# A change to a kernel

A Trainium2 kernel in raw Bass. Each change is traced through the code before it is run; then its result is given, and at the end why.

## The inputs

From the reference program:

~~~python
kernel_name = 'mk_sandwich_d1_jaxref_r4_2db92d'
_drawn_inputs = setup_inputs
def setup_inputs(seed: int=0):
    np.random.seed(seed)
    _w = jnp.asarray
    def _L0_attn_setup():
        import jax, jax.numpy as jnp
        import numpy as np
        DIM = 256
        EPS = 1e-05
        def _layernorm(x, w, b):
            mu = jnp.mean(x, axis=-1, keepdims=True)
            var = jnp.mean(jnp.square(x - mu), axis=-1, keepdims=True)
            return (x - mu) * jax.lax.rsqrt(var + EPS) * w + b
        key = jax.random.key(seed)
        ks = jax.random.split(key, 7)
        C = DIM
        x = jax.random.normal(ks[0], (4, 1024, C), dtype=jnp.float32)
        norm_w = jnp.ones((C,), dtype=jnp.float32)
        norm_b = jnp.zeros((C,), dtype=jnp.float32)
        s = 1.0 / np.sqrt(C)
        qkv_w = jax.random.uniform(ks[1], (3 * C, C), dtype=jnp.float32, minval=-s, maxval=s)
        qkv_b = jax.random.uniform(ks[2], (3 * C,), dtype=jnp.float32, minval=-s, maxval=s)
        proj_w = jax.random.uniform(ks[3], (C, C), dtype=jnp.float32, minval=-s, maxval=s)
        proj_b = jax.random.uniform(ks[4], (C,), dtype=jnp.float32, minval=-s, maxval=s)
        return {'x': x, 'norm_w': norm_w, 'norm_b': norm_b, 'qkv_w': qkv_w, 'qkv_b': qkv_b, 'proj_w': proj_w, 'proj_b': proj_b}
    _L0_attn_in = _L0_attn_setup()
    def _L0_ffn_setup():
        import jax, jax.numpy as jnp
        import numpy as np
        B, M, D = (4, 512, 256)
        N, P = (64, 32)
        key = jax.random.key(seed)
        k1, k2, k3, k4 = jax.random.split(key, 4)
        x = jax.random.normal(k1, (B, M, D), dtype=jnp.float32)
        phi = jax.random.normal(k2, (D, N, P), dtype=jnp.float32) * (1.0 / np.sqrt(D))
        W = jax.random.normal(k3, (N, D, D), dtype=jnp.float32) * (1.0 / np.sqrt(D))
        b = jax.random.normal(k4, (N, D), dtype=jnp.float32) * 0.01
        return {'x': x, 'phi': phi, 'W': W, 'b': b}
    _L0_ffn_in = _L0_ffn_setup()
    _d = {'L0_attn_x': _L0_attn_in['x'], 'L0_attn_norm_w': _L0_attn_in['norm_w'], 'L0_attn_norm_b': _L0_attn_in['norm_b'], 'L0_attn_qkv_w': _L0_attn_in['qkv_w'], 'L0_attn_qkv_b': _L0_attn_in['qkv_b'], 'L0_attn_proj_w': _L0_attn_in['proj_w'], 'L0_attn_proj_b': _L0_attn_in['proj_b'], 'L0_ffn_phi': _L0_ffn_in['phi'], 'L0_ffn_W': _L0_ffn_in['W'], 'L0_ffn_b': _L0_ffn_in['b']}
    _x0 = _d['L0_attn_x']
    _d['L0_attn_x'] = jax.random.normal(jax.random.fold_in(jax.random.key(seed), 1), (2, 2048, 256), dtype=_x0.dtype)
    del _x0
    return _d
def setup_inputs(seed=0):
    import zlib
    import numpy as np
    out = dict(_drawn_inputs(seed))
    spreads = {'L0_attn_norm_w': (1.0, 0.2), 'L0_attn_norm_b': (0.0, 0.1)}
    factors = {'L0_attn_proj_b': 8.0, 'L0_ffn_b': 8.0}
    for name, (base, spread) in spreads.items():
        noise = np.random.default_rng([zlib.crc32(name.encode()), seed]).standard_normal(out[name].shape)
        drawn = base * np.exp(spread * noise) if base else spread * noise
        out[name] = jnp.asarray(drawn.astype(out[name].dtype))
    for name, factor in factors.items():
        out[name] = (out[name] * factor).astype(out[name].dtype)
    return out
~~~

## The kernel

This version passes the check below. Parts that the changes do not touch are left out, as marked.

~~~python
import math
from contextlib import ExitStack
import concourse.bass as bass
from concourse import mybir
F32 = mybir.dt.float32
F16 = mybir.dt.float16
I32 = mybir.dt.int32
ALU = mybir.AluOpType
ACT = mybir.ActivationFunctionType
AX_X = mybir.AxisListType.X
AX_XY = mybir.AxisListType.XY
P = 128
# ... lines 13 to 31 left out
class Count:
    def __init__(self, eng, sem):
        self.eng, self.sem, self.base, self.n = eng, sem, 0, 0
    def add(self, ins):
        ins.then_inc(self.sem, 1)
        self.n += 1
        return ins
    def wait(self):
        self.eng.wait_ge(self.sem, self.base + self.n)
    def wait_apart(self):
        wait_apart(self.eng, self.sem, self.base + self.n)
    def enter(self, i, per):
        self.outer = (self.base, self.n, per)
        self.base, self.n = self.base + self.n + i * per, 0
    def leave(self, turns):
        base, n, per = self.outer
        assert self.n == per, (self.n, per)
        self.base, self.n = base + n + turns * per, 0
def build(nc, x, norm_w, norm_b, qkv_w, qkv_b, proj_wT, proj_b, phi, ffn_w, ffn_bT, out):
    B, T, C = x.shape
    N, D, _ = ffn_w.shape
    NP = phi.shape[1] * phi.shape[2]
    Q = phi.shape[2]
    NJ = T // P
# ... lines 56 to 58 left out
    NT = NP // P
# ... lines 60 to 72 left out
    with ExitStack() as ctx:
# ... lines 74 to 86 left out
        r_y = sb("r_y", [P, B * NT * C])
# ... lines 88 to 101 left out
        yf = r_y[:, :].rearrange("p (b t c) -> p b t c", b=B, t=NT)
        yl0 = r_y[:, :].bitcast(F16).rearrange("p (b t h c) -> p b t h c", b=B, t=NT, h=2)[:, :, :, 0, :]
        yh0 = r_1[:, 4096:6160].bitcast(F16).rearrange("p (b t c) -> p b t c", b=B, t=NT // 2)
        yhl1 = r_xn[:, 4096:8208].bitcast(F16).rearrange("p (t b c) -> p b t c", b=B, t=NT // 2)
        def yh(b, t):
            return yh0[:, b, t, 0:C + 1] if t < NT // 2 else yhl1[:, b, t - NT // 2, 0:C + 1]
        def yl(b, t):
            return yl0[:, b, t] if t < NT // 2 else yhl1[:, b, t - NT // 2, YC:YC + C]
# ... lines 110 to 143 left out
        eT1 = r_xn[:, 2048:4096].bitcast(F16).rearrange("p (h t m) -> p h t m", h=2, t=NT)
# ... lines 145 to 149 left out
        eT0 = a.take(2048, F16).rearrange("p (h t m) -> p h t m", h=2, t=NT)
# ... lines 151 to 170 left out
        wmx, wtop, bmx = sm.take(NT // 2 + 1), sm.take(1), sm.take(1)
# ... lines 172 to 176 left out
        ymx = sm.take(NT)
# ... lines 178 to 183 left out
        mvC = sm.take(4).rearrange("p (w s) -> p w s", w=2)
        tl = sm.take(16).rearrange("p (w s) -> p w s", w=2)
        te = sm.take(6).rearrange("p (w s) -> p w s", w=2)
# ... lines 187 to 189 left out
        psM = ctx.enter_context(nc.psum_tensor("psM", [P, 2048], F32))
        bk = [psM[:, i * 512:(i + 1) * 512] for i in range(4)]
# ... lines 192 to 197 left out
        dve_own, pool_own = sem("dve_own"), sem("pool_own")
# ... lines 199 to 232 left out
        stats_read = sem("stats_read")
        last_ready = sem("last_ready")
        l_done, m1_ready, m0_ready = sem("l_done"), sem("m1_ready"), sem("m0_ready")
# ... lines 236 to 241 left out
        eh_ready, el_ready = [sem(f"eh_ready{b}") for b in range(B)], [sem(f"el_ready{b}") for b in range(B)]
# ... lines 243 to 245 left out
        eps_ready, var_ready, fin_ready = sem("eps_ready"), sem("var_ready"), sem("fin_ready")
# ... lines 247 to 259 left out
        H_BANKS = [bk[0], bk[1], psL_[0], psL_[1], psL_[2], psL_[3], bk[2], bk[3], bk[0], bk[1], psL_[0], psL_[1], psL_[2], bk[2], bk[2], bk[2]]
        H_AFTER = [0, 0, 0, 0, 0, 0, 0, 0, 2, 4, 6, 8, 10, 14, 28, 30]
        base = E1[:, 0:512].rearrange("p (w c) -> p w c", w=2)
        last_fo = E1[:, 512:1024].rearrange("p (w c) -> p w c", w=2)
        last_u = E1[:, 1024:1536].rearrange("p (w c) -> p w c", w=2)
        FOLD = [bk[w][:, 288:288 + EP * GJ] for w in range(2)]
        X1_AT = {0: 0, 2: 1, 4: 2, 6: 3, 8: 4, 10: 5, 11: 6, 12: 7}
        X1_AFTER = [0, 1, 0, 3, 2, 5, 6, 4]
        X1_BANK = [bk[3 - j // 4 % 2].bitcast(F16) for j in X1_AT]
        block = ctx.enter_context(nc.Block())
        @block.sync
        def _(sp):
# ... lines 272 to 298 left out
            sp.dma_start(Wx, w_v[NT - 1]).then_inc(W2_loaded, 16)
            for w in range(2):
                sp.dma_start(byx[:, w], b_v[NT - 2 + w]).then_inc(b23_loaded, 16)
            def load_d(j):
                sp.dma_start(dB, d_dram[bass.ds(j, 1)].rearrange("j p g m -> p (j g m)")).then_inc(dB_loaded, 16)
            def block_io(nb, last):
                for j in range(NJ):
                    store_d(nb, j)
                    if last and j == 9:
# ... lines 308 to 315 left out
                    if j % 4 == 3 and not last:
                        sp.wait_ge(W_max, (nb - 1) * TB + (q + 1))
                        sp.dma_start(Wx, w_v[bass.ds((nb - 1) * TB + (q + NT // 2 - 1), 1)].rearrange(
# ... lines 319 to 323 left out
            with sp.Fori(1, NB - 1) as nb:
# ... lines 325 to 327 left out
            sp.dma_start(Wz, w_v[NT - 1]).then_inc(W3_loaded, 16)
# ... lines 329 to 350 left out
            with sp.Fori(3, NJ) as j:
# ... lines 352 to 357 left out
            for b in (1, 0):
                sp.wait_ge(last_ready, 2 - b)
                sp.dma_start(out_v[:, b, NJ - 1, :], last_fo[:, 1 - b, :]).then_inc(out_stored[1 - b], 16)
# ... lines 361 to 363 left out
        def _(pool):
# ... lines 365 to 372 left out
            own.wait()
            nc.gpsimd.affine_select(out=ident[:, :], in_=ident[:, :], compare_op=ALU.not_equal, fill=1.0,
                                    base=0, pattern=[[-1, P]], channel_multiplier=1).then_inc(pool_const, 1)
# ... lines 376 to 378 left out
            def fold_weights():
                own.add(nc.gpsimd.memset(w_fold[:, :], 0.0))
                own.add(nc.gpsimd.memset(fmask, 0.0))
                own.wait()
                for q in range(EP):
                    own.add(nc.gpsimd.affine_select(out=w_fold[:, :].rearrange("p (q r) -> p q r", q=EP),
                                                    in_=w_fold[:, :].rearrange("p (q r) -> p q r", q=EP),
                                                    compare_op=ALU.not_equal, fill=1.0, base=-Q * q,
                                                    pattern=[[0, EP], [-1, Q]], channel_multiplier=1))
                    own.wait()
                    own.add(nc.gpsimd.memset(fmask[q * Q:(q + 1) * Q, q, :], 1.0))
                    own.wait()
# ... lines 391 to 394 left out
            def x_terms(g):
# ... lines 396 to 401 left out
                own.add(nc.gpsimd.tensor_scalar(e2, mvx[:, b, tn, 1], 1.0 + EPS, EPS * EPS, ALU.mult, ALU.add))
                own.wait()
                own.add(rsqrt(r1[:, b, tn], e2))
                own.add(nc.gpsimd.tensor_scalar(nm, mvx[:, b, tn, 0], -1.0, 0.0, ALU.mult, ALU.add))
                own.wait()
                nc.gpsimd.tensor_tensor(n1[:, b, tn], nm, r1[:, b, tn], ALU.mult).then_inc(n1_ready, 1)
            def residual_terms(b):
# ... lines 409 to 411 left out
                own.add(nc.gpsimd.tensor_scalar(e1, mvx[:, b, :, 1], EPS, 1.0, ALU.add, ALU.mult))
                own.add(nc.gpsimd.tensor_scalar(nm, mvx[:, b, :, 0], -1.0, 0.0, ALU.mult, ALU.add))
                own.wait()
                own.add(rsqrt(r0[:, b], e1))
                own.wait()
                nc.gpsimd.tensor_tensor(n0[:, b], nm, r0[:, b], ALU.mult).then_inc(r0_ready, 1)
# ... lines 418 to 422 left out
            nc.gpsimd.tensor_scalar(ident16, ident, 1.0, 0.0, ALU.mult, ALU.add).then_inc(ident16_ready, 1)
            fold_weights()
            def y_terms(b, p):
# ... lines 426 to 431 left out
                own.add(nc.gpsimd.tensor_scalar(e, ssq[:, b, t2], 1.0 / C, EPS, ALU.mult, ALU.add))
                own.wait()
                rsqrt(ry[:, b, t2], e).then_inc(ry_ready, 1)
            def x3_terms(b, p):
# ... lines 436 to 442 left out
                own.add(nc.gpsimd.tensor_scalar(e, mv2[:, b, t2, 1], EPS, X_SCALE ** -2, ALU.add, ALU.mult))
                own.add(nc.gpsimd.tensor_scalar(nm, mv2[:, b, t2, 0], -1.0, 0.0, ALU.mult, ALU.add))
                own.wait()
                own.add(rsqrt(r3[:, b, t2], e))
                own.wait()
                nc.gpsimd.tensor_tensor(n3[:, b, t2], nm, r3[:, b, t2], ALU.mult).then_inc(r3_ready, 1)
            def x3_lo(b, p):
                t2 = slice(2 * p, 2 * p + 2)
                pool.wait_ge(x3h_ready, X_AT[b, p] + 1)
                nc.gpsimd.tensor_tensor(x3n[:, b, t2, 1, :], xy[:, b, t2, :], x3n[:, b, t2, 0, :],
                                        ALU.subtract).then_inc(x3l_ready, 1)
# ... lines 454 to 462 left out
            own.add(nc.gpsimd.tensor_tensor(ny.rearrange("p (b j) -> p b j", b=B), n0, ry, ALU.mult))
# ... lines 464 to 467 left out
            def lo_second(j):
                pool.wait_ge(eh_ready[0], 2 * j + 2)
                nc.gpsimd.tensor_tensor(eT0[:, 1, 8:16, :].rearrange("p t m -> p (t m)"), ET0[:, 1024:2048],
                                        eT0[:, 0, 8:16, :].rearrange("p t m -> p (t m)"), ALU.subtract).then_inc(el_pool, 1)
            def mean(b, seq):
                t = tl[:, 1 - b, :]
                wait_apart(pool, u_copied, seq + 1)
                nc.gpsimd.tensor_scalar(t[:, 2:3], t[:, 0:1], -1.0 / C, 0.0, ALU.mult, ALU.add).then_inc(mean_ready, 1)
            def finish(b, j, seq, n):
                w = 1 - b
                t = tl[:, w, :]
                wait_apart(pool, usq_ready, seq + 3)
                own.add(nc.gpsimd.tensor_scalar(t[:, 4:5], t[:, 3:4], 1.0 / C, t[:, 1:2], ALU.mult, ALU.add))
                own.wait()
                own.add(rsqrt(t[:, 5:6], t[:, 4:5]))
                own.wait()
                own.add(nc.gpsimd.tensor_tensor(t[:, 6:7], t[:, 5:6], t[:, 2:3], ALU.mult))
                own.wait()
                own.add(nc.gpsimd.tensor_tensor(t[:, 7:8], ny[:, bass.ds(j + b * NJ, 1)], t[:, 6:7], ALU.add))
                own.wait_apart()
                own.add(nc.gpsimd.tensor_scalar(fz[:, w, :], u[:, w, :], t[:, 5:6], t[:, 7:8], ALU.mult, ALU.add))
                own.wait()
                wait_apart(pool, out_stored[w], 16 * n + 16)
                nc.gpsimd.tensor_tensor(fo[:, w, :], fz[:, w, :],
                                        xres[:, b, bass.ds(j, 1), :].rearrange("p j c -> p (j c)"),
                                        ALU.add).then_inc(fin_ready, 1)
            def last_rsqrt(b):
                w = 1 - b
                pool.wait_ge(eps_ready, w + 1)
                pool.wait_ge(var_ready, w + 1)
# ... lines 498 to 503 stand in the diff
                finish(1, j, 2 * j, j)
                mean(0, 2 * j + 1)
            with pool.Fori(0, NJ - 2) as j:
                own.enter(j, 10)
                comb_pool(j)
# ... lines 509 to 515 stand in the diff
        @block.scalar
        def _(act):
            act.dma_start(pb_rows[Q - 1:Q], proj_b.rearrange("(o c) -> o c", o=1)).then_inc(rows_loaded, 16)
            act.dma_start(bT[:, :, :], ffn_bT.rearrange("(k p) n -> p k n", p=P)).then_inc(rows_loaded, 16)
            act.sem_inc(d_copied, 2)
            act.sem_inc(ysum_ready, 2)
            def copy(o, i, scale=1.0):
                return nc.scalar.activation(o, i, ACT.Copy, scale=scale)
            def bias_rows():
                act.wait_ge(brow_done, 1)
                copy(b_rows, bk[1][0:N, 0:C]).then_inc(brow_ready, 1)
                act.wait_ge(brow_ready, 1)
                act.dma_start(b_dram, b_rows.unsqueeze(1).broadcast_to([N, Q, C])).then_inc(b_stored, 16)
            def xhat(t):
                b, j = t // NJ, t % NJ
                act.wait_ge(n1_ready, GROUP_OF[b, j] + 1)
                if t >= 4:
                    act.wait_ge(xh_used, t - 3)
                nc.scalar.activation(xbuf[:, t % 4, 0:C - 1], xres[:, b, j, 0:C - 1], ACT.Identity,
                                     bias=n1[:, b, j:j + 1], scale=r1[:, b, j:j + 1]).then_inc(xh_ready, 1)
            def xT_copy(p):
                b, j = 2 * p // NJ, 2 * p % NJ
                act.wait_ge(xh_used, 2 * p + 2)
                copy(xx[:, 1 - b, j:j + 2], bk[2 + p % 2][:, :].rearrange("p (j c) -> p j c", j=2)).then_inc(xT_evac, 1)
            def weights_copy():
                act.wait_ge(wprod_done, 1)
                copy(G, bk[0][:, :].rearrange("p (k c) -> p k c", k=K)).then_inc(wprod_evac, 1)
                act.wait_ge(wprod_done, 2)
                copy(U, bk[1][:, :].rearrange("p (k c) -> p k c", k=K)).then_inc(wprod_evac, 1)
            def S_copy(b):
# ... lines 546 to 580 left out
            def xd_hi(p):
                act.wait_ge(xd_turned, p + 1)
                copy(xxT[:, 1, 2 * p:2 * p + 2, 0].rearrange("p j k t -> p j (k t)"),
                     bk[3][:, :].rearrange("p (j c) -> p j c", j=2)).then_inc(xdh_ready, 1)
# ... lines 585 to 587 left out
            def tanh(nb, j):
                act.wait_ge(d_done, nb * NJ + (j + 1))
                act.wait_ge(s_split, nb * NJ + (j + 1))
                nc.scalar.activation(tF[:, j % 2, :], bk[j % 2][:, :], ACT.Tanh, scale=khalf).then_inc(t_ready, 1)
            def d_copy(nb, j):
                act.wait_ge(d_stored[j % 2], nb * (32 * NJ) + (64 * (j // 2) + 16))
                copy(dS[:, j % 2, :], bk[j % 2][:, :]).then_inc(d_copied, 1)
            def token_sums_copy():
                act.wait_ge(xs_done, 1)
                for b in range(B):
                    copy(xsum[:, b], bk[2 + b][:, :]).then_inc(xs_copied, 1)
            def half_sums_copy():
                act.wait_ge(xhalf_done, 1)
                copy(xhalf, bk[2][:, 0:K * B]).then_inc(xhalf_ready, 1)
# ... lines 602 to 651 left out
            def block_act(nb, last):
                for j in range(NJ):
                    tanh(nb, j)
                    d_copy(nb, j)
                    if j % 4 == 2 and not last:
# ... lines 657 to 659 left out
                    if last and j - 2 in X1_AT:
                        x1_copy(X1_AT[j - 2])
                    if last and j in (5, 7, 9, 11):
                        y_hi((j - 5) // 2)
                if last:
                    y_hi(4)
                    y_hi(5)
            with act.Fori(1, NB - 1) as nb:
# ... lines 668 to 680 left out
            def expo(b, j, g):
                c = slice(512 * g, 512 * g + 512)
                src = logits_at(j) if b else E0
                w = 1 - b
                if b:
                    act.wait_ge(l_added, 4 * j + g + 1)
                nc.scalar.activation(E[b][:, c], src[:, c], ACT.Exp, bias=ebias[:, w, g:g + 1],
                                     scale=kap[:, 0:1]).then_inc(E_ready[b], 1)
            def exps(b, j, first):
                if b and not first:
                    act.wait_ge(ET_ready[1], 2 * j)
                act.wait_ge(m1_ready if b else m0_ready, j + 1)
                for g in range(GJ):
                    expo(b, j, g)
            def his(b, j):
                if b:
                    act.wait_ge(comb_done, 2 * j - 1)
                else:
                    act.wait_ge(comb_done, 2 * j)
                hi(b, j, 0)
                hi(b, j, 1)
            def eps_square(b, z, done):
                nc.scalar.activation(tl[:, 1 - b, 1:2], z, ACT.Square, scale=epsc).then_inc(done, 1)
            def u_copy(b, seq):
                w = 1 - b
                act.wait_ge(comb_done, seq + 1)
                act.wait_ge(fin_ready, seq + 1)
                nc.scalar.activation(u[:, w, :], bk[3 - b][:, 0:C], ACT.Copy, accum_out=tl[:, w, 0:1])
                eps_square(b, bk[3 - b][:, C:C + 1], u_copied)
            def u_square(b, seq):
                w = 1 - b
                act.wait_ge(mean_ready, seq + 1)
# ... lines 713 to 718 stand in the diff
                exps(0, j, False)
                his(1, j)
                u_square(1, 2 * j - 2)
                u_copy(0, 2 * j - 1)
                his(0, j)
                u_square(0, 2 * j - 1)
            slots_out_act(1)
            slots_out_act(3)
            exps(1, 0, True)
            act.wait_ge(m0_ready, 1)
            for g in range(GJ):
                expo(0, 0, g)
            y_hi(6)
            hi(1, 0, 0)
            hi(1, 0, 1)
            y_hi(7)
# ... lines 735 to 742 stand in the diff
        @block.vector
        def _(dve):
            own = Count(dve, dve_own)
            V = nc.vector
            dve.sem_inc(s_split, 2)
            dve.sem_inc(slots_evac, 4)
            dve.sem_inc(usq_ready, 2)
            dve.sem_inc(y_out, 2)
            for i in range(2):
                dve.sem_inc(d_stored[i], 16)
                dve.sem_inc(out_stored[i], 16)
            V.memset(xbuf[:, :, C - 1:C], 1.0).then_inc(ones_ready, 1)
            def stats(g):
                b, j, n = X_GROUPS[g]
                dve.wait_ge(x_loaded[g], 16)
                if g >= 2:
                    dve.wait_ge(stats_x, g - 1)
                for i in range(n):
                    own.add(V.bn_stats(stat[:, g % 2, i, :], xres[:, b, j + i, :]))
                own.wait()
                for i in range(n):
                    ins = V.bn_aggr(mvx[:, b, j + i, :], stat[:, g % 2, i, :])
                ins.then_inc(stats_x, 1)
            def bias_columns():
                for s in range(KS):
                    own.add(V.tensor_tensor_reduce(junk[:, s, :], w_raw[:, s, :], bbc, 1.0, 0.0, ALU.mult, ALU.add,
                                                   bcol[:, s:s + 1]))
            def weight_scale():
                dve.wait_ge(par_loaded, 16 * N_PAR)
                own.add(V.tensor_tensor(w_aug, w_raw, wbc.unsqueeze(1).broadcast_to([P, KS, C]), ALU.mult))
            def centre_projection():
                own.add(V.tensor_reduce(wm, wpT, AX_X, ALU.add))
                own.wait()
                own.add(V.tensor_scalar(wm, wm, 1.0 / C, None, ALU.mult))
                own.wait()
                V.tensor_tensor(wpT, wpT, wm.unsqueeze(2).broadcast_to([P, K, C]), ALU.subtract).then_inc(wprime_ready, 1)
            def proj_bias():
# ... lines 780 to 782 left out
                own.wait()
                own.add(V.tensor_scalar(pbm[P - Q:P, 1:2], pbm[P - Q:P, 0:1], 1.0 / C, None, ALU.mult))
                own.wait()
                own.add(V.tensor_scalar(pb_rows, pb_rows, pbm[P - Q:P, 1:2], None, ALU.subtract))
# ... lines 787 to 789 left out
            def primed_weights():
                own.wait()
                own.add(V.tensor_tensor(w_aug[:, :, 0:C - 1], w_aug[:, :, 0:C - 1],
                                        w_aug[:, :, C - 1:C].broadcast_to([P, KS, C - 1]), ALU.subtract))
                own.wait()
# ... lines 795 to 810 left out
            def pow2_scale(i, top, least, done):
                c = slice(i, i + 1)
                own.add(V.tensor_scalar(gm[:, c], top, least, None, ALU.max))
                own.wait()
                own.add(V.tensor_scalar(gm[:, c].bitcast(I32), gm[:, c].bitcast(I32), 0x7F800000, None, ALU.bitwise_and))
                own.wait()
                own.add(V.tensor_scalar(isg[:, c], gm[:, c], 2.0 ** -TOP_EXP, None, ALU.mult))
                own.wait()
# ... lines 819 to 824 left out
            V.tensor_reduce(gm[0:1, 0:1], bk[0][0:1, 0:P], AX_X, ALU.max).then_inc(phi_top, 1)
            dve.wait_ge(phi_spread, 1)
            pow2_scale(0, bk[0][:, C:C + 1], 2.0 ** -100, phi_scale)
            dve.wait_ge(phi_scale, 1)
            own.add(V.tensor_scalar(kap[:, 0:1], isg[:, 0:1], 1.0 / X_SCALE, None, ALU.mult))
            own.add(V.tensor_scalar(kap[:, 1:2], isg[:, 0:1], -1.0 / X_SCALE, None, ALU.mult))
            own.add(V.tensor_scalar(khalf, isg[:, 0:1], 0.5 / X_SCALE, None, ALU.mult))
# ... lines 832 to 834 left out
            for k in range(K):
                for src, c in phi_quadrants(k):
                    own.add(V.tensor_scalar(phs[:, 0, k, c].rearrange("p (t c) -> p t c", c=Q), src, sg[:, 0:1], None, ALU.mult))
            own.wait()
            for k in range(K):
                for src, c in phi_quadrants(k):
                    ins = V.scalar_tensor_tensor(phs[:, 1, k, c].rearrange("p (t c) -> p t c", c=Q), src, sg[:, 0:1],
                                                 phs[:, 0, k, c].rearrange("p (t c) -> p t c", c=Q), ALU.mult, ALU.subtract)
            ins.then_inc(phi_split, 1)
            def add_x(b, p):
# ... lines 845 to 849 left out
                for t in range(2):
                    V.scalar_tensor_tensor(xy[:, b, 2 * p + t, :], xres[:, b, 2 * p + t, :], r0[:, b, 2 * p + t:2 * p + t + 1],
                                           bank[:, t], ALU.mult, ALU.add).then_inc(y_added, 1)
            def split(nb, j):
                dve.wait_ge(t_ready, nb * NJ + (j + 1))
                dve.wait_ge(slots_used, nb * NJ + (j + 1))
                own.add(V.tensor_scalar(thl[:, j % 2, 0], tF[:, j % 2], S_SCALE, None, ALU.mult))
                own.wait()
                V.scalar_tensor_tensor(thl[:, j % 2, 1], tF[:, j % 2], S_SCALE, thl[:, j % 2, 0],
                                       ALU.mult, ALU.subtract).then_inc(s_split, 1)
            def residual(b, p):
                dve.wait_ge(ry_ready, Y_AT[b, p] + 1)
                for t in (2 * p, 2 * p + 1):
                    own.add(V.scalar_tensor_tensor(xres[:, b, t, :], xy[:, b, t, :], ry[:, b, t:t + 1],
                                                   xres[:, b, t, :], ALU.mult, ALU.add))
            def stats_x2(b, p):
                i = X_AT[b, p]
                own.wait()
# ... lines 868 to 871 left out
                own.wait()
# ... lines 873 to 875 left out
            def xd_diff(p):
# ... lines 877 to 880 left out
                V.tensor_tensor(xd[:, o2], xy[:, 0, t2, :], xy[:, 1, t2, :], ALU.subtract).then_inc(xd_ready, 1)
            def xd_lo(p):
                dve.wait_ge(xdh_ready, p + 1)
                V.tensor_tensor(xxT[:, 1, 2 * p:2 * p + 2, 1].rearrange("p j k t -> p j (k t)"),
                                bk[3][:, :].rearrange("p (j c) -> p j c", j=2),
                                xxT[:, 1, 2 * p:2 * p + 2, 0].rearrange("p j k t -> p j (k t)"),
                                ALU.subtract).then_inc(xdl_ready, 1)
# ... lines 888 to 901 left out
            def block_dve(nb, last):
                for j in range(1, NJ):
                    split(nb, j)
                    if j % 4 == 2:
                        y_bias((nb - 1) * TB + j // 4, j // 4, bk[2 + j // 4 % 2], by[:, j // 4 % 2],
                               b_loaded[j // 4 % 2], (nb - 1) * (8 * TB) + (16 * (j // 8) + 16))
                    if j % 4 == 1 and not last:
                        weight_max((nb - 1) * TB + j // 4)
                    if last and j == 1:
                        weight_max((NB - 2) * TB)
                        top_of()
                    if last and j == 4:
                        top_scale(bk[3][:, 0:EP])
                    if last and j in (6, 8, 10, 12):
                        y_lo((j - 6) // 2)
                if not last:
# ... lines 918 to 923 left out
            def top_of():
                dve.wait_ge(ysum_ready, 2 + NT // 2)
                own.add(V.tensor_reduce(pm[:, 1:2], ymx[:, 0:NT // 2], AX_X, ALU.max))
                dve.wait_ge(W_max, NT // 2 + 1)
                own.add(V.tensor_reduce(wtop, wmx, AX_X, ALU.max))
                own.wait()
                own.add(V.tensor_tensor(pm[:, 1:2], pm[:, 1:2], bmx, ALU.max))
                own.wait()
                own.add(V.scalar_tensor_tensor(pm[:, 1:2], wtop, float(T * C), pm[:, 1:2], ALU.mult, ALU.max))
                own.wait()
                own.add(V.transpose(topT, pm[:, 1:2].broadcast_to([P, Q])))
                own.wait()
                own.add(V.tensor_reduce(top4[:, EP:EP + 1], topT, AX_X, ALU.max))
                own.wait()
                V.tensor_scalar(top4[:, 0:EP], fmask[:, :, 0], top4[:, EP:EP + 1], None, ALU.mult).then_inc(top_masked, 1)
            def top_scale(folded):
                dve.wait_ge(top_folded, 1)
                own.add(V.tensor_reduce(top4[:, EP:EP + 1], folded, AX_X, ALU.max))
                own.wait()
                pow2_scale(1, top4[:, EP:EP + 1], 2.0 ** -100, scale_ready)
                dve.wait_ge(scale_ready, 1)
                V.tensor_scalar(epsc, sg[:, 1:2], math.sqrt(EPS), 2.0 ** 37, ALU.mult, ALU.min).then_inc(all_scales, 1)
            def slots_out(nb, halves, first=False):
                dve.wait_ge(slots_used, nb * NJ + (NJ + 2))
                if first:
                    dve.wait_ge(xhalf_ready, 1)
                for i in halves:
                    k, b = i // 2, i % 2
                    V.tensor_scalar(slT[:, k, :, b, :],
                                    psL[:, i * 512:(i + 1) * 512].rearrange("p (n q) -> p n q", q=Q),
                                    (0.5 - b) / (X_SCALE * S_SCALE), xhalf[:, i:i + 1],
                                    ALU.mult, ALU.add).then_inc(slots_evac, 1)
# ... lines 956 to 966 left out
            def y_lo(i):
# ... lines 968 to 970 left out
                if h < 2:
                    V.scalar_tensor_tensor(yl0[:, b, t4], yf[:, b, t4, :], sg[:, 1:2], yh0[:, b, t4, 0:C],
                                           ALU.mult, ALU.subtract).then_inc(yl_ready, 1)
                else:
                    u4 = slice(4 * h - 8, 4 * h - 4)
                    V.scalar_tensor_tensor(yhl1[:, b, u4, YC:YC + C], yf[:, b, t4, :], sg[:, 1:2], yhl1[:, b, u4, 0:C],
                                           ALU.mult, ALU.subtract).then_inc(yl_ready, 1)
            split(1, 0)
            slots_out(0, range(2 * K), True)
            with dve.Fori(1, NB - 1) as nb:
                own.enter(nb - 1, NJ)
                block_dve(nb, False)
                own.leave(NB - 2)
            block_dve(NB - 1, True)
            def lo(b, j, half):
                dve.wait_ge(eh_ready[b], 2 * j + 1 + half)
                V.tensor_tensor(eT[b][:, 1, 8 * half:8 * half + 8, :].rearrange("p t m -> p (t m)"),
                                ET[b][:, 1024 * half:1024 * half + 1024],
                                eT[b][:, 0, 8 * half:8 * half + 8, :].rearrange("p t m -> p (t m)"),
                                ALU.subtract).then_inc(el_ready[b], 1)
            def turn(b, j, half):
                dve.wait_ge(E_ready[b], 4 * j + 2 * half + 2)
                g2 = slice(2 * half, 2 * half + 2)
                V.transpose(ET[b].rearrange("p (t g r) -> p g t r", g=GJ, r=Q)[:, g2],
                            E[b].rearrange("p (g t c) -> p g t c", g=GJ, c=Q)[:, g2]).then_inc(ET_ready[b], 1)
            def turns(b, j):
                dve.wait_ge(eh_ready[b], 2 * j)
                if b:
                    dve.wait_ge(el_ready[1], 2 * j)
                else:
                    dve.wait_ge(el_ready[0], j)
                    dve.wait_ge(el_pool, j)
            def l_max(j, g):
                dve.wait_ge(l_done, 4 * j + g + 1)
                own.add(V.tensor_reduce(lmax[:, 0, g:g + 1], logits_at(j)[:, 512 * g:512 * g + 512], AX_X, ALU.max))
            def mask(w, done):
                V.tensor_tensor(fmax[:, w], lmax[:, w].unsqueeze(1).broadcast_to([P, EP, GJ]), fmask,
                                ALU.mult).then_inc(done, 1)
            def mask1():
                own.wait()
                mask(0, m1_masked)
            def mask0(j):
                dve.wait_ge(l_added, 4 * j + 4)
                mask(1, m0_masked)
            def add_max(j, g):
                c = slice(512 * g, 512 * g + 512)
                V.tensor_tensor_reduce(E0[:, c], logits_at(j)[:, c], dB[:, c], 1.0, -3.0e38, ALU.add, ALU.max,
                                       lmax[:, 1, g:g + 1]).then_inc(l_added, 1)
            def exp_bias(w, j, bank, folded, done):
                dve.wait_ge(folded, j + 1)
# ... lines 1021 to 1031 stand in the diff
                add_max(j, 0)
                add_max(j, 1)
                exp_bias(0, j, FOLD[1], m1_folded, m1_ready)
                if first:
                    y_lo(7)
                add_max(j, 2)
                add_max(j, 3)
                mask0(j)
                lo(0, j - 1, 0)
                turns(1, j)
                turn(1, j, 0)
                exp_bias(1, j, FOLD[0], m0_folded, m0_ready)
# ... lines 1044 to 1052 stand in the diff
            l_max(0, 2)
            y_lo(5)
            slots_out(NB - 1, (0, 2))
            l_max(0, 3)
            mask1()
            dve.wait_ge(dB_loaded, 16)
            for g in range(GJ):
                add_max(0, g)
            mask0(0)
            exp_bias(0, 0, psL_[3][:, 0:EP * GJ], m1_folded, m1_ready)
            y_bias3(0)
            y_bias3(1)
            for i in range(2):
                dve.wait_ge(d_stored[i], 64 * (NB * NJ // 2) + 16)
            turn(1, 0, 0)
            y_bias3(2)
            exp_bias(1, 0, FOLD[0], m0_folded, m0_ready)
            y_bias3(3)
            turn(1, 0, 1)
            dve.wait_ge(yp_done, NB * TB)
# ... lines 1073 to 1094 stand in the diff
                V.bn_stats(stat[:, 0, w, :], bk[3 - b][:, 0:C]).then_inc(stats_read, 1)
                dve.wait_ge(stats_read, 1 + w)
                V.bn_aggr(mvC[:, w, :], stat[:, 0, w, :]).then_inc(var_ready, 1)
            dve.wait_ge(ET_ready[1], 2 * NJ)
            last_base(1)
            last_base(0)
            lo(0, NJ - 1, 1)
            last_tail(1)
            last_out(1)
            last_tail(0)
            last_out(0)
        @block.tensor
        def _(pe):
            mm = nc.tensor.matmul
            pe.sem_inc(slots_used, 2)
            pe.wait_ge(pool_const, 1)
            def bias_rows():
                pe.wait_ge(rows_loaded, 32)
                for k in range(K):
                    ins = mm(bk[1][0:N, k * P:(k + 1) * P], bT[:, k, :], ident[:, :], start=True, stop=True)
                ins.then_inc(brow_done, 1)
            def weight_products():
                pe.wait_ge(wprime_ready, 1)
                wq, wk, wv = w_aug[:, 0:K], w_aug[:, K:2 * K], w_aug[:, 2 * K:3 * K]
                for i in range(K):
                    for k in range(K):
                        ins = mm(bk[0][:, i * C:(i + 1) * C], wk[:, k, i * P:(i + 1) * P], wq[:, k, :], start=(k == 0), stop=(k == K - 1))
                ins.then_inc(wprod_done, 1)
                for i in range(K):
                    for k in range(K):
# ... lines 1125 to 1127 left out
                        ins = mm(bk[1][:, i * C:(i + 1) * C], wv[:, k, i * P:(i + 1) * P], wpT[:, k, :], start=(k == 0), stop=(k == K - 1))
                ins.then_inc(wprod_done, 1)
            def s_tile(t):
# ... lines 1131 to 1139 left out
                for k in range(K):
                    o = t % 2 * C + k * P
                    ins = nc.tensor.transpose(bk[2 + p % 2][:, o:o + P], xbuf[:, t % 4, k * P:(k + 1) * P], ident[:, :])
                ins.then_inc(xh_used, 1)
            def phi_turn():
                pe.wait_ge(phi_max, 1)
                pe.wait_ge(wprod_evac, 1)
                nc.tensor.transpose(bk[0][0:1, 0:P], pm[:, 0:1], ident[:, :]).then_inc(phi_row, 1)
            def phi_broadcast():
                pe.wait_ge(phi_top, 1)
                mm(bk[0][:, C:C + 1], one_row, gm[0:1, 0:1], start=True, stop=True).then_inc(phi_spread, 1)
# ... lines 1151 to 1183 left out
            for i in range(WARM):
                mm(bk[0][:, 0:P], ident[:, :], ident[:, :], start=True, stop=True)
# ... lines 1186 to 1201 left out
            def turn_xd(p):
# ... lines 1203 to 1207 left out
                for t in range(2):
                    for k in range(K):
                        o = t * C + k * P
                        ins = nc.tensor.transpose(bk[3][:, o:o + P], xd[:, 2 * (p % 2) + t, k * P:(k + 1) * P], ident[:, :])
# ... lines 1212 to 1215 left out
            def d_tile(nb, j):
                pe.wait_ge(d_copied, nb * NJ + (j + 1))
                for k in range(K):
                    for hx, hp in ((0, 0), (0, 1), (1, 0)):
                        ins = mm(bk[j % 2][:, :].rearrange("p (q m) -> p q m", q=EP), xxT[:, 1, j, hx, k, :],
# ... lines 1221 to 1234 left out
            def y_product(yb_, q, last):
                if last and q:
                    pe.wait_ge(x1_copied, (0, 2, 4, 7)[q])
                if last and q == 1:
# ... lines 1239 to 1243 left out
                for b in range(B):
                    for k in range(K):
                        for n in range(EP):
                            ins = mm(bk[2 + q % 2][n * Q:(n + 1) * Q, b * C:(b + 1) * C], slT[:, k, n * TB + q, b, :],
# ... lines 1248 to 1261 left out
            def token_sums():
# ... lines 1263 to 1265 left out
                for b in range(B):
                    for r in range(NJ // GJ):
                        for g in range(GJ):
                            ins = mm(bk[2 + b][g * Q:(g + 1) * Q, :], ones16[:, :],
                                     x3n[:, b, r * GJ + g].rearrange("p h c -> p (h c)"), start=(r == 0), stop=(r == NJ // GJ - 1))
                ins.then_inc(xs_done, 1)
            def half_sums():
                pe.wait_ge(xs_copied, B)
                for k in range(K):
                    for b in range(B):
                        for h in range(2):
                            ins = mm(bk[2][:, k * B + b:k * B + b + 1], xsum[:, b, h * C + k * P:h * C + (k + 1) * P], half_mean,
# ... lines 1278 to 1306 left out
            def slots_ahead(nb, j, last):
# ... lines 1308 to 1310 left out
                elif not last:
                    d_tile(nb + 1, j + 2 - NJ)
            def block_pe(nb, last):
                for j in range(NJ):
                    slots_ahead(nb, j, last)
                    if last and j in X1_AT:
                        turn_x1(X1_AT[j], j // 4)
                    if last and j == 3:
                        pe.wait_ge(x1_copied, 2)
                        top_fold(bk[3][:, 0:EP])
                    if j % 4 == 1:
                        y_product(nb - 1, j // 4, last)
                    if last and j == NJ - 3:
                        first_logits(0)
                    if last and j == NJ - 2:
# ... lines 1326 to 1342 left out
            with pe.Fori(1, NB - 1) as nb:
                block_pe(nb, False)
            block_pe(NB - 1, True)
            def high(b, t, acc, first):
                mm(acc, eT[b][:, 0, t, :], yh(b, t), start=first, stop=False)
                mm(acc[:, 0:C], eT[b][:, 0, t, :], yl(b, t), start=False, stop=False)
            def low(b, t, acc, last):
                return mm(acc, eT[b][:, 1, t, :], yh(b, t), start=False, stop=last)
            def lows_ready(b, j, half, last):
                if b:
                    pe.wait_ge(el_ready[1], 2 * j + half + 1)
                elif half and last:
                    pe.wait_ge(el_ready[0], NJ + 1)
                else:
                    pe.wait_ge(el_pool if half else el_ready[0], j + 1)
            def combine(b, j, seq, more, first=False):
                acc = bk[3 - b][:, 0:C + 1]
                if first:
                    pe.wait_ge(E1_ready, 4)
                    pe.wait_ge(m0_masked, 1)
                    pe.wait_ge(zcol_ready, 3)
                else:
                    pe.wait_ge(u_copied, seq - 1)
                pe.wait_ge(eh_ready[b], 2 * j + 1)
                for t in range(NT):
                    if first and t in (0, 8, 12):
                        pe.wait_ge(yl_ready, {0: 4, 8: 6, 12: 8 - b}[t])
                    if t == 8:
                        if more and not b and not first:
                            fold(1, j + 1, FOLD[0], m0_masked, m0_folded)
                        pe.wait_ge(eh_ready[b], 2 * j + 2)
# ... lines 1374 to 1383 stand in the diff
                pe.wait_ge(m0_masked, j)
                pe.wait_ge(x1_loaded, 16 * j - 16)
                for g in range(GJ):
                    logits(j, g, x1_now.rearrange("p (h k t) -> p h k t", h=2, k=K))
            def y_product3(q):
                if q == 0:
                    pe.wait_ge(slots_evac, NB * 4 + 2)
                    pe.wait_ge(slots_evac_act, 2)
                if q == TB - 1:
                    pe.wait_ge(m1_ready, 1)
                if q < 2:
                    W, loaded, value = Wt[:, q], W_loaded[q], (NB - 1) * (8 * TB) + 16
                else:
                    W, loaded, value = ((Wx, W2_loaded, 16), (Wz, W3_loaded, 16))[q - 2]
                pe.wait_ge(loaded, value)
                t = (NB - 1) * TB + q
                for b in range(B):
                    for k in range(K):
                        for n in range(EP):
                            ins = mm(psL_[q][n * Q:(n + 1) * Q, b * C:(b + 1) * C], slT[:, k, n * TB + q, b, :],
                                     W[:, n, k, :], start=(k == 0), stop=(k == K - 1))
                ins.then_inc(yp_done, 1)
            first_logits(3)
            y_product3(0)
            fold(0, 0, psL_[3][:, 0:EP * GJ], m1_masked, m1_folded)
            y_product3(1)
            y_product3(2)
            pe.wait_ge(E1_ready, 1)
            fold(1, 0, FOLD[0], m0_masked, m0_folded)
            y_product3(3)
# ... lines 1414 to 1418 left out
            with pe.Fori(1, NJ - 1) as j:
# ... lines 1420 to 1450 left out
~~~

## The check

Each version is built for the chip and then run in the instruction-level simulator with its race detector on. The run must end, and the outputs must be finite and agree with the reference within bounds. A version can fail by a data race, a semaphore race, a deadlock, NaN or inf, wrong values, a read of memory that it has not written, or a refusal by the build. The simulator fills memory that was never written with NaN and refuses most reads of bytes that still belong to an earlier tile.

## Change 1, to the kernel above

~~~diff
--- before.py
+++ after.py
@@ -498,6 +498,7 @@
                 own.add(nc.gpsimd.tensor_tensor(te[:, w, 1:2], te[:, w, 0:1], mvC[:, w, 1:2], ALU.add))
                 own.wait()
                 rsqrt(te[:, w, 2:3], te[:, w, 1:2]).then_inc(rstd_ready, 1)
+            pool.wait_ge(el_ready[1], 2)
             lo_second(0)
             def comb_pool(j):
                 mean(1, 2 * j)
@@ -509,7 +510,9 @@
                 lo_second(j + 1)
                 finish(0, j, 2 * j + 1, j)
                 own.leave(NJ - 2)
-            comb_pool(NJ - 2)
+            mean(1, 2 * NJ - 4)
+            mean(0, 2 * NJ - 3)
+            finish(1, NJ - 2, 2 * NJ - 4, NJ - 2)
             last_rsqrt(1)
             finish(0, NJ - 2, 2 * NJ - 3, NJ - 2)
             last_rsqrt(0)
@@ -713,6 +716,19 @@
                 act.wait_ge(usq_ready, seq + 1)
                 nc.scalar.activation(ujunk[:, w, :], u[:, w, :], ACT.Square, bias=tl[:, w, 2:3],
                                      accum_out=tl[:, w, 3:4]).then_inc(usq_ready, 1)
+            def last_act(j):
+                exps(1, j, False)
+                u_copy(1, 2 * j - 2)
+                act.wait_ge(m0_ready, j + 1)
+                expo(0, j, 0)
+                expo(0, j, 1)
+                his(1, j)
+                expo(0, j, 2)
+                expo(0, j, 3)
+                u_square(1, 2 * j - 2)
+                u_copy(0, 2 * j - 1)
+                his(0, j)
+                u_square(0, 2 * j - 1)
             def comb_act(j):
                 exps(1, j, False)
                 u_copy(1, 2 * j - 2)
@@ -735,8 +751,9 @@
             hi(0, 0, 0)
             hi(0, 0, 1)
             act.wait_ge(all_scales, 1)
-            with act.Fori(1, NJ) as j:
+            with act.Fori(1, NJ - 1) as j:
                 comb_act(j)
+            last_act(NJ - 1)
             for b in (1, 0):
                 act.wait_ge(stats_read, 2 - b)
                 nc.scalar.activation(te[:, 1 - b, 0:1], bk[3 - b][:, C:C + 1], ACT.Square, scale=epsc).then_inc(eps_ready, 1)
@@ -1021,11 +1038,12 @@
                 own.add(V.tensor_reduce(m1[:, w], bank.rearrange("p (q g) -> p g q", q=EP), AX_X, ALU.max))
                 own.wait()
                 V.tensor_scalar(ebias[:, w], m1[:, w], kap[:, 1:2], E_LOG, ALU.mult, ALU.add).then_inc(done, 1)
-            def comb_dve(j, first=False):
+            def comb_dve(j, first=False, last=False):
                 for g in range(GJ):
                     l_max(j, g)
                 mask1()
                 if first:
+                    lo(1, 0, 0)
                     lo(1, 0, 1)
                 dve.wait_ge(ET_ready[0], 2 * j)
                 wait_apart(dve, dB_loaded, 16 * j + 16)
@@ -1044,9 +1062,12 @@
                 turn(1, j, 1)
                 turns(0, j)
                 turn(0, j, 0)
-                turn(0, j, 1)
+                if not last:
+                    turn(0, j, 1)
                 lo(1, j, 0)
                 lo(1, j, 1)
+                if last:
+                    turn(0, j, 1)
             l_max(0, 0)
             l_max(0, 1)
             y_lo(4)
@@ -1073,22 +1094,24 @@
             turn(0, 0, 0)
             turn(0, 0, 1)
             y_lo(6)
-            lo(1, 0, 0)
-            comb_dve(1, True)
-            with dve.Fori(2, NJ) as j:
+            comb_dve(1, first=True)
+            with dve.Fori(2, NJ - 1) as j:
                 own.enter(j - 2, 6)
                 comb_dve(j)
-                own.leave(NJ - 2)
+                own.leave(NJ - 3)
+            comb_dve(NJ - 1, last=True)
             lo(0, NJ - 1, 0)
             def last_base(b):
                 w = 1 - b
                 own.add(V.tensor_scalar(base[:, w, :], xres[:, b, NJ - 1, :], ny[:, NJ - 1 + b * NJ:NJ + b * NJ], None, ALU.add))
             def last_out(b):
                 w = 1 - b
+                dve.wait_ge(var_ready, 1 + w)
+                own.add(V.tensor_scalar(last_u[:, w, :], bk[3 - b][:, 0:C], mvC[:, w, 0:1], None, ALU.subtract))
+                own.wait()
                 dve.wait_ge(rstd_ready, 1 + w)
-                own.add(V.tensor_scalar(last_u[:, w, :], bk[3 - b][:, 0:C], mvC[:, w, 0:1], te[:, w, 2:3], ALU.subtract, ALU.mult))
-                own.wait()
-                V.tensor_tensor(last_fo[:, w, :], last_u[:, w, :], base[:, w, :], ALU.add).then_inc(last_ready, 1)
+                V.scalar_tensor_tensor(last_fo[:, w, :], last_u[:, w, :], te[:, w, 2:3], base[:, w, :],
+                                       ALU.mult, ALU.add).then_inc(last_ready, 1)
             def last_tail(b):
                 w = 1 - b
                 dve.wait_ge(comb_done, 2 * NJ - b)
@@ -1374,10 +1397,13 @@
                     high(b, t, acc, t == 0)
                 if more and (b or first):
                     fold(1 - b, j + 1, FOLD[b], (m0_masked, m1_masked)[b], (m0_folded, m1_folded)[b])
-                for t in range(NT):
+                order = list(range(NT))
+                if first and not b:
+                    order = order[8:] + order[:8]
+                for t in order:
                     if t % 8 == 0:
                         lows_ready(b, j, t // 8, not more)
-                    ins = low(b, t, acc, t == NT - 1)
+                    ins = low(b, t, acc, t == order[-1])
                 ins.then_inc(comb_done, 1)
             def next_logits(j):
                 pe.wait_ge(E1_ready, 4 * j)
~~~

### Trace

1. The hunks in order.
- Pool: a new `pool.wait_ge(el_ready[1], 2)` stands before `lo_second(0)`.
- Pool: the peeled `comb_pool(14)` becomes mean(1,28), mean(0,29), finish(1,14,28,14). This touches `mean_ready`, `usq_ready`, `tl`, `u`.
- Act: `last_act` is added, with `his(1, j)` between the two halves of the b=0 exps. The loop is shortened to j=1..14 and j=15 is peeled.
- DVE: `lo(1,0,0)` moves into the first `comb_dve`, after `mask1()`. For the last turn, `turn(0,j,1)` moves behind both `lo(1,j,·)`. The loop runs j=2..14 with `own.leave(NJ - 3)`.
- DVE `last_out`: a new `var_ready` wait, a subtract out of `bk[3-b]`, then a `scalar_tensor_tensor`.
- PE: in the first combine with b=0, the low tiles run 8..15 and then 0..7.

NJ = 2048/128 = 16 and NT = 64·32/128 = 16.

2. The new pool wait. `el_ready[1]` reaches 2 at `lo(1,0,1)` inside `comb_dve(1, first=True)`. Does DVE need pool's `lo_second(0)` before that point?
- DVE first passes `l_max(1,g)`, which needs `l_done` 5..8 from PE's logits of j=1.
- The waits ahead of these logits are for `y_out` 15 to 18, and none of them comes from pool.
- `el_pool` is first needed on PE in the low part of combine(0,0), and on DVE in `turns(0,1)`, which comes later.
- PE's order in lines 1414 to 1418 is left out. The passing code already had `lo(1,0,1)` after `l_max(1,·)` and `mask1()`, and combine(1,0) needs `el_ready[1]` 2 for its half 1. So the logits of j=1 must be issued before the low part of combine(1,0).
- A cycle needs combine(0,0) before the logits of j=1. The seq numbering gives b=1 seq 2j and b=0 seq 2j+1, and `comb_done` is counted in that order, so combine(1,0) precedes combine(0,0). No cycle forms.
- One engine increments `el_ready[1]` in steps of 1, so the value 2 has a single meaning.

3. The moved `lo(1,0,0)`.
- It waits `eh_ready[1]` 1, met by `hi(1,0,0)` on Act before the loop.
- It reads `ET1`, which is next written by `turn(1,1,0)` after `turns(1,1)` waits `el_ready[1]` 2. That wait covers both lo calls.
- Its write to the low half of `eT1` is read by PE after `lows_ready` waits `el_ready[1]` 1.
- The increment order stays half 0, then half 1.
- The fold that precedes the lows in combine(1,0) waits `m1_masked` 2, given by `mask1()` just ahead, so moving the lo behind it stalls nothing.

4. The reordered lows for first, b=0.
- At t=8, `lows_ready(0,0,1,False)` waits `el_pool` 1, from `lo_second(0)`, now after `el_ready[1]` 2.
- At t=0 it waits `el_ready[0]` 1, from `lo(0, j - 1, 0)` in `comb_dve(1)`.
- Both waits remain, since `t % 8 == 0` hits 8 and 0.
- `start` is set only in `high` at t=0. `stop` moves to t=7, the last issued. The Trainium skill, "PSUM — Partial Sum Buffer", states that the last flag has no effect on the accumulation, and that matmuls complete in program order.
- `ins` is the last issued matmul, so `comb_done` still marks the whole sum.

5. Pool tail. mean(0,29) now precedes finish(1,14,28). Does the overwritten `tl` clash?
- mean(1) uses `tl[:,0]` and mean(0) uses `tl[:,1]`. finish(1) reads only `tl[:,0]`.
- `tl[:,1,2]` was last read on pool by finish(0,13,27), which is earlier on the queue and closed by `own.wait()`. It was last read on Act by u_square(0,27), whose `usq_ready` 30 that finish waited on.
- The order of `mean_ready` is unchanged: 29, then 30.

Is there a cycle? mean(0,29) waits `u_copied` 30 from u_copy(0,29), which waits `comb_done` 30 and `fin_ready` 30. finish(1,14,28) has not yet run, so does 30 exist without it?
- Without a preset, finish seq s brings `fin_ready` to s+1, and u_copy(1,0) waiting for 1 would need finish(0), which needs u_copy(0). A preset must therefore exist, and its line is left out.
- In the passing loop, u_copy(1,2j) must be met after finish of seq 2j−2 or 2j−1, giving counts 2j−1+p or 2j+p.
- The write-after-read on `u[:, w]` needs only finish(seq−2), which gives seq−1+p = seq+1, so p=2. This matches the printed presets of 2 for `usq_ready` and `d_copied`.
- With p=2, the count 30 comes from finish(27), before this tail, and no cycle forms.
- With p=1 the new order would hang: u_copy(0,29) would need finish(28), which is queued behind mean(0,29). The printed arithmetic (`usq_ready, seq + 3` against `seq + 1`, two buffers w) points to 2.
- The `own` count is unaffected, since `mean` adds nothing to it.

6. `last_act(15)`.
- After expo(0,15,0) and expo(0,15,1), `E_ready[0]` is 62. `his(1,15)` waits `comb_done` 29, and `hi` (left out) follows DVE's `turn(1,15,·)`. Those turns precede `turns(0,15)` on DVE and need `E_ready[1]` 64, already given.
- `m0_ready` 16 comes from `exp_bias(1,15)`, and the wait is kept.
- The `exps` call for b=0 has no other wait, because the `ET_ready[1]` and `l_added` waits are under `if b`. Nothing is dropped.
- DVE: turn(0,15,0) needs 4·15+2 = 62, which is met. lo(1,15,0) and lo(1,15,1) need `eh_ready[1]` 31 and 32, from his(1,15). turn(0,15,1) needs 64, from the last two expos, which have no further wait.
- u_square(1,28) waits `mean_ready` 29 and is met by mean(1,28). his(0,15) needs `comb_done` 30 and both b=0 turns, neither of which depends on it.

7. The late turn(0,15,1).
- It writes part of `ET0`, and `turns(0,15)` earlier waited `eh_ready[0]` 30, `el_ready[0]` 15 and `el_pool` 15, covering the old readers.
- It reads `E0` groups 2 and 3 under `E_ready[0]` 64.
- `ET_ready[0]` still counts 31, then 32.
- lo(0,15,0) afterwards waits `eh_ready[0]` 31.

8. DVE counts. The loop has 13 turns, j=2..14, and `leave(NJ - 3)` is 13. Per turn there are 4 `l_max` adds plus 2 `exp_bias` adds, 6 in all, so the peeled turn continues from the right base. `wait_apart(dve, dB_loaded, 256)` now gets a plain integer. Its body is left out, but `comb_dve(1)` calls it with an integer too.

9. `last_out`.
- `var_ready` 1+w orders the read of `mvC[:, w, 0:1]` after `bn_aggr` on the same engine.
- The subtract reads `bk[3-b]` before `rstd_ready`. Act reads column C of the same bank for `te`, after `stats_read`, and increments `eps_ready`.
- Before the change, `rstd_ready` came after pool's `eps_ready` wait, which put Act's read ahead of DVE's. Now DVE waits only `var_ready`, which is its own `bn_aggr`.
- For b=1, Act passes `stats_read` 1 and reads `bk[2][:, 256:257]` while DVE, after `var_ready` 1, reads `bk[2][:, 0:256]`, on all 128 partitions. No semaphore links the two.
- The same skill page says two engines on one bank and quadrant collide, reads against reads and disjoint columns included. The `stats_read` wait in the passing code exists to keep Act behind `bn_stats` on exactly this bank.
- The same gap exists for b=0 on `bk[3]`.
- The arithmetic, (u − mean)·rstd + base, is unchanged, and the operands are legal: one PSUM input, then SBUF only.

10. Weighing. The reorderings in steps 2 to 8 close, with the unseen `fin_ready` preset as a small hang risk. Step 9 leaves Act's Square read and DVE's subtract read of `bk[2]` unordered on every schedule. The forecast is a PSUM bank conflict reported as a data race in the tail.

Verdict before the run: it fails with a data race (chance of passing: 17 in 100).

### Result

The version failed with a data race.

~~~text
PsumBankConflict: PSUM bank conflict (core 0): DVE READ(psM) and the earlier Activation READ(psM) both use PSUM bank 6, partitions 0-31, and nothing orders them: the earlier instruction is Activation instruction #593 and engine DVE is only synchronized with Activation instructions through #591.
Prior Instruction I-2241 : ACT Activation wait:S[stats_read]>=1 out=[dt.float32@small_set+656:[[700, 128], [1, 1]]] in=[dt.float32@psM_set+1280:[[2048, 128], [1, 1]], 0, dt.float32@small_set+508:[[700, 128], [1, 1]], 0] func=ActivationFunctionType.Square  update:S[eps_ready]++1
Current Instruction I-3408 : DVE TensorScalarPtr wait:S[var_ready]>=1 out=[dt.float32@r_1_set+1024:[[6160, 128], [1, 256]]] in=[dt.float32@psM_set+1024:[[2048, 128], [1, 256]], dt.float32@small_set+636:[[700, 128], [1, 1]]] op0=AluOpType.subtract reverse0=False op1=AluOpType.bypass reverse1=False apply_transpose=False is_tensor_scalar_addr=False is_scalar_tensor_tensor=False is_tensor_tensor_scan=False negate_second_output=False  update:S[dve_own]++1
~~~

## Trying a fix

Step 9 found it: Activation #593 (I-2241) is the Square on `psM_set+1280`, I-3408 the early subtract on `psM_set+1024`, both in PSUM bank 6. DVE knows Activation only through #591. `last_out` must also wait on `eps_ready`, for both values of `b`.

~~~diff
--- before.py
+++ after.py
@@ -1108,4 +1108,5 @@
                 w = 1 - b
                 dve.wait_ge(var_ready, 1 + w)
+                dve.wait_ge(eps_ready, 1 + w)
                 own.add(V.tensor_scalar(last_u[:, w, :], bk[3 - b][:, 0:C], mvC[:, w, 0:1], None, ALU.subtract))
                 own.wait()
~~~

Act raises `eps_ready` to 1 after its `bk[2]` read and to 2 after `bk[3]`, so `1 + w` matches each subtract. Each Square needs only `stats_read` from the preceding `last_tail(b)`, so the wait adds no cycle. The subtract still precedes the `rstd_ready` wait. Square #593 was reached, so `last_act` got past its `fin_ready` waits. A fault hidden later in the tail is the remaining risk. Chance of passing: 88 in 100.

The patched version passed the check.

The run confirms that waiting on `eps_ready` removes the conflict and that no later fault stood behind it; the patched version was not run on a chip. The patch cures the fault. It gives up only the overlap of DVE's subtract with Act's Square: the subtract still stands ahead of the `rstd_ready` wait, as the change intended. `last_out` serves both values of `b`, so no other place is left to mend there.

## Why change 1 failed

The rule comes from the Trainium skill, "PSUM — Partial Sum Buffer": two engines may not use one bank and quadrant at once, reads against reads and disjoint columns included.

In the original kernel the PSUM read stood behind `dve.wait_ge(rstd_ready, 1 + w)`. Pool's `last_rsqrt` raises that semaphore only after `pool.wait_ge(eps_ready, w + 1)`, so Act's read had finished.

By that page, if the two reads overlap in time on a chip, the run can end with status 1004 and the reads can return wrong data (not run).

The trace in hindsight. Step 9 decided it: it found that the moved subtract lost the `eps_ready` → `rstd_ready` chain, and it holds.

Several steps rested on left-out lines. Step 2 inferred PE's order around the logits of j=1. Step 3 assumed that `fold` waits `m1_masked` 2. Step 4 took `more` as true in the first `combine`, whose call is left out. Step 5 inferred a `fin_ready` preset of 2. Step 6 assumed the waits inside `hi`, and step 8 assumed the body of `wait_apart`. The patched version keeps all those reorderings and adds one wait, so in the simulator none of them hangs or races. The b=0 conflict on `bk[3]` follows from the code but was not reported, since the message names the b=1 pair.

To carry over. When a PSUM read or write is moved ahead of a semaphore wait, list what that wait ordered indirectly through other engines. Then check every other engine's access to the same bank and quadrant, including reads of different columns.
